# A change to a kernel

A Trainium2 kernel in raw Bass. Each change is traced through the code before it is run; then its result is given, and at the end why.

## The inputs

From the reference program:

~~~python
kernel_name = 'mk_conv_preact_d2_conv_nchw384_r4_25cd39'
_drawn_inputs = setup_inputs
def setup_inputs(seed: int=0):
    np.random.seed(seed)
    _w = jnp.asarray
    def _rec_inputs():
        import jax
        import jax.numpy as jnp
        _gk = jax.random.key(seed)
        x = -0.0002221 + 1 * jax.random.normal(jax.random.fold_in(_gk, 1), (16, 96, 16, 16), jnp.float32)
        return x
    x = _rec_inputs()
    def _L0_conv_setup():
        import jax, jax.numpy as jnp
        import numpy as np
        from jax import lax
        NUM_HEADS = 8
        EPS = 1e-12
        def _l2norm(t):
            n = jnp.sqrt(jnp.sum(t * t, axis=-1, keepdims=True))
            return t / jnp.maximum(n, EPS)
        key = jax.random.key(seed)
        k1, k2, k3, k4 = jax.random.split(key, 4)
        b, c, h, w = (16, 96, 16, 16)
        x = jax.random.normal(k1, (b, c, h, w), dtype=jnp.float32)
        w_qkv = jax.random.normal(k2, (3 * c, c), dtype=jnp.float32) * (1.0 / np.sqrt(c))
        w_dw = jax.random.normal(k3, (3 * c, 1, 3, 3), dtype=jnp.float32) * (1.0 / 3.0)
        w_proj = jax.random.normal(k4, (c, c), dtype=jnp.float32) * (1.0 / np.sqrt(c))
        temperature = jnp.ones((1, NUM_HEADS, 1, 1), dtype=jnp.float32)
        return {'x': x, 'w_qkv': w_qkv, 'w_dw': w_dw, 'w_proj': w_proj, 'temperature': temperature}
    _L0_conv_all = _L0_conv_setup()
    _L0_conv_in = {k: v for k, v in _L0_conv_all.items() if k in ('w_qkv', 'w_dw', 'w_proj', 'temperature')}
    del _L0_conv_all
    def _L1_conv_setup():
        import jax, jax.numpy as jnp
        import numpy as np
        B, C, H, W = (32, 96, 28, 28)
        E, HID, K = (4, 96, 2)
        key = jax.random.key(seed)
        ks = jax.random.split(key, 5)
        x = jax.random.normal(ks[0], (B, C, H, W), jnp.float32)
        gate_w = jax.random.normal(ks[1], (C, E), jnp.float32) * 0.02
        gate_b = jnp.zeros((E,), jnp.float32)
        w1 = jax.random.normal(ks[2], (E, HID, C), jnp.float32) * 0.02
        b1 = jnp.zeros((E, HID), jnp.float32)
        w2 = jax.random.normal(ks[3], (E, C, HID), jnp.float32) * 0.02
        b2 = jnp.zeros((E, C), jnp.float32)
        return {'x': x, 'gate_w': gate_w, 'gate_b': gate_b, 'w1': w1, 'b1': b1, 'w2': w2, 'b2': b2}
    _L1_conv_all = _L1_conv_setup()
    _L1_conv_in = {k: v for k, v in _L1_conv_all.items() if k in ('gate_w', 'gate_b', 'w1', 'b1', 'w2', 'b2')}
    del _L1_conv_all
    return {'x': x, 'L0_conv_w_qkv': _L0_conv_in['w_qkv'], 'L0_conv_w_dw': _L0_conv_in['w_dw'], 'L0_conv_w_proj': _L0_conv_in['w_proj'], 'L0_conv_temperature': _L0_conv_in['temperature'], 'L1_conv_gate_w': _L1_conv_in['gate_w'], 'L1_conv_gate_b': _L1_conv_in['gate_b'], 'L1_conv_w1': _L1_conv_in['w1'], 'L1_conv_b1': _L1_conv_in['b1'], 'L1_conv_w2': _L1_conv_in['w2'], 'L1_conv_b2': _L1_conv_in['b2']}
def setup_inputs(seed=0):
    import zlib
    import numpy as np
    out = dict(_drawn_inputs(seed))
    spreads = {'L0_conv_temperature': (1.0, 0.6),
     'L1_conv_gate_b': (0.0, 0.8),
     'L1_conv_b1': (0.0, 0.335),
     'L1_conv_b2': (0.0, 0.1)}
    factors = {'L1_conv_gate_w': 8.0}
    for name, (base, spread) in spreads.items():
        noise = np.random.default_rng([zlib.crc32(name.encode()), seed]).standard_normal(out[name].shape)
        drawn = base * np.exp(spread * noise) if base else spread * noise
        out[name] = jnp.asarray(drawn.astype(out[name].dtype))
    for name, factor in factors.items():
        out[name] = (out[name] * factor).astype(out[name].dtype)
    return out
~~~

## The kernel

This version passes the check below. Parts that the changes do not touch are left out, as marked.

~~~python
from contextlib import ExitStack
import concourse.bass as bass
from concourse import mybir
ALU = mybir.AluOpType
ACT = mybir.ActivationFunctionType
AX = mybir.AxisListType
F32 = mybir.dt.float32
F16 = mybir.dt.float16
BF16 = mybir.dt.bfloat16
B, C, H, W = 16, 96, 16, 16
HW = H * W
PAIRS = B // 2
T = 2 * HW
TILES = T // 128
TAPS = 9
HEADS = 8
D = C // HEADS
GROUP = C // 32
EXPERTS = 4
ED = EXPERTS * C
MT = ED // 128
QK = 2 * C
GN_EPS = 1e-5
L2_EPS = 1e-12
X_SCALE = 16.0
W_SCALE = 16.0
TINY = 1e-20
URANK = 6
U = 2 * URANK
VP = W + 2
VLEN = H * VP
PACKS = 6
NT = PAIRS * TILES
EARLY = 4 * TILES
HT = PAIRS * MT
CHAIN_COLS = [(0, 2), (2, 6), (6, 10), (10, 20), (20, 24), (24, 28), (28, 30), (30, 32)]
TURN_CHAIN = {0: 1, 1: 2, 3: 3, 5: 4, 7: 5}
X_CHAIN = [0, 1, 1, 2, 2, 3, 3, 3]
Y_CHAIN = [3, 3, 4, 4, 5, 5, 6, 7]
STATS_BEFORE = [1, 3, 5, 10, 12, 14, 15, 16]
RELU_DVE = (2, 5, 14, 17)
CONSTS = [("ident", 128), ("avg", C), ("dev", C), ("head", C), ("slot", D), ("tri", 16),
          ("sel", 2), ("part", 3)]
CONST_AT = {}
# ... lines 45 to 48 left out
CONST_W = _at
def build(nc, x, w_qkv, w_dw, w_proj, temperature, gate_w, gate_b, w1, b1, w2, b2, consts, out):
    ctx = ExitStack()
    with ctx:
        def sb(name, shape, dt=F32):
            return ctx.enter_context(nc.sbuf_tensor(name, shape, dt))
        def sem(name):
            return ctx.enter_context(nc.semaphore(name))
# ... lines 57 to 81 left out
        v_taps = sb("v_taps", [C, TAPS])
# ... lines 83 to 111 left out
        x_b = [sb(f"x_b{p}", [128, *grid], F16) for p in range(2)]
        x_c = [sb(f"x_c{p}", [C, *grid[1:]], F16) for p in range(2)]
        x_lo = [sb(f"x_lo{p}", [C, *grid], F16) for p in range(2)]
        v_acc = [sb(f"v_acc{p}", [C, 2, VLEN]) for p in range(2)]
        qk_sb = sb("qk_sb", [128, TILES, QK])
        qk_sq = sb("qk_sq", [128, TILES, QK])
        sq_sum = sb("sq_sum", [128, 2, QK])
# ... lines 119 to 180 left out
        def ps(name, width=512):
            return ctx.enter_context(nc.psum_tensor(name, [128, width], F32))
# ... lines 183 to 187 left out
        mix_ps = ps("mix_ps")
# ... lines 189 to 193 left out
        MEAN, DEVI, VAR = 0, 32, 64
        SQ, RK = QK, QK + 4
        COUNT, BIAS = 0, 64
        def logit_ps(p):
            if p < 4:
                return small_ps[:, 96 + 16 * p:112 + 16 * p]
            return mix_ps[:, QK + 16 * (p - 4):QK + 16 * (p - 3)]
        in_w = sem("in_w")
        in_dw = sem("in_dw")
        in_late = sem("in_late")
# ... lines 204 to 228 left out
        norm_done = sem("norm_done")
# ... lines 230 to 238 left out
        tap_done = sem("tap_done")
# ... lines 240 to 258 left out
        out_done = sem("out_done")
# ... lines 260 to 264 left out
        logit_free = sem("logit_free")
# ... lines 266 to 292 left out
        def wait(eng, s, value):
            if value > 0:
                eng.wait_ge(s, value)
# ... lines 296 to 304 left out
        def v_window(dy, dx):
            at = (1 + dy) * VP + 2 + dx
            return v_ps[0:C, :].rearrange("c (b s) -> c b s", b=2)[:, :, at:at + VLEN]
# ... lines 308 to 375 left out
        def _(eng):
            eng.dma_start(cst[:, :], consts).then_inc(in_c, 16)
            def copy_late():
                eng.wait_ge(late_T, 1)
                eng.copy(w1_hi[:, :, :], mix_ps[0:C, 0:ED].rearrange("p (m d) -> p m d", m=MT)).then_inc(late_set, 1)
                eng.copy(wprojT[:, :], out_ps[0:C, 0:C])
                for m in range(MT):
# ... lines 383 to 385 left out
            def high_weights(g):
                eng.wait_ge(wc_full, g + 1)
                eng.copy(w_a[0:C, 3 * g:3 * g + 3, :], wc[:, 3 * g:3 * g + 3, :]).then_inc(wc_hi_set, 1)
            def centre_tap(i):
                eng.wait_ge(v_ready, i + 1)
                wait(eng, out_done, i - 1)
                if i == 0:
                    eng.wait_ge(prep, 6)
                eng.activation(v_acc[i % 2][:, :, :], v_window(0, 0), ACT.Copy, scale=v_taps[:, 4:5])\
                   .then_inc(v_init, 1)
            def take_qk(i, b):
                eng.wait_ge(tile_done, TILES * i + 2 * b + 2)
                wait(eng, gram_done, i)
                src = qk_ps[b][:, 0:2 * QK].rearrange("p (t o) -> p t o", t=2)
                eng.copy(qk_sb[:, 2 * b:2 * b + 2, :], src)
                eng.activation(qk_sq[:, 2 * b:2 * b + 2, :], src, ACT.Square).then_inc(qk_taken, 1)
            def square_dev(k):
                lo, hi = CHAIN_COLS[k]
                eng.wait_ge(mean_ready, k + 1)
                eng.activation(dev2[:, lo:hi], small_ps[0:C, DEVI + lo:DEVI + hi], ACT.Square).then_inc(dev_ready, 1)
            def normalise(i):
                p = i % 2
                eng.wait_ge(norm_done, X_CHAIN[i] + 1)
                wait(eng, lo_mid, i - 1)
                for b in range(2):
                    a = eng.activation(xs[p][:, b * HW:(b + 1) * HW], x_sb[:, i, b * HW:(b + 1) * HW], ACT.Identity,
                                       scale=rstd[:, 2 * i + b:2 * i + b + 1], bias=shift[:, 2 * i + b:2 * i + b + 1])
                a.then_inc(xs_ready, 1)
                eng.wait_ge(xs_ready, i + 1)
                wait(eng, tile_done, 4 * (i - 1))
                if i < 2:
                    eng.wait_ge(pads_set, i + 1)
# ... lines 418 to 430 left out
            def heads_exp(a):
                eng.wait_ge(max_ready, a + 1)
                for b in range(2):
                    e = eng.activation(sc_exp[:, b, :], sc_qk[:, b, :], ACT.Exp, bias=neg_max[:, b:b + 1],
                                       accum_out=sc_sum[:, b:b + 1])
                e.then_inc(exp_ready, 1)
            def take_mix(a):
                eng.wait_ge(mix_done, a + 1)
                wait(eng, out_done, a)
                eng.copy(mix_sb[:, :, :], mix_ps[0:C, 0:QK].rearrange("p (b o) -> p b o", b=2)).then_inc(mix_ready, 1)
            def normalise2(i):
                at = 16 + 2 * i
                eng.wait_ge(norm_done, Y_CHAIN[i] + 1)
                wait(eng, gate_done, i - 3)
                wait(eng, xn2_lo_ready, i - 3)
                for b in range(2):
                    a = eng.activation(xn2[i % 4][:, b * HW:(b + 1) * HW], x_sb[:, i, b * HW:(b + 1) * HW],
                                       ACT.Identity, scale=rstd[:, at + b:at + b + 1], bias=shift[:, at + b:at + b + 1])
                a.then_inc(xn2_ready, 1)
                eng.wait_ge(xn2_ready, i + 1)
                eng.copy(xn2_hi[:, i, :], xn2[i % 4][:, :]).then_inc(xn2_hi_ready, 1)
            def relu(h):
                m, n = h // MT, h % MT
                eng.wait_ge(hid_done, h + 1)
                eng.activation(hidden[:, m, n, :], hid_ps[h % 4], ACT.Relu, bias=b1_scaled[:, n:n + 1])\
                   .then_inc(hid_by_act, 1)
            def gate_exps(c):
                eng.wait_ge(g_in_ready, c + 1)
                eng.activation(g_exp[:, chunk(c), :], g_in[:, chunk(c), :], ACT.Exp).then_inc(g_exp_ready, 1)
            def top_exps(c):
                eng.wait_ge(top_diff_ready, c + 1)
                eng.activation(top_exp[:, chunk(c)], top_diff[:, chunk(c)], ACT.Exp).then_inc(top_exp_ready, 1)
# ... lines 463 to 471 left out
            high_weights(1)
            high_weights(2)
            for i in range(PAIRS):
                if i > 0:
                    take_qk(i - 1, 1)
                centre_tap(i)
                if i == 0:
                    square_dev(TURN_CHAIN[i])
                if i + 1 < PAIRS:
                    normalise(i + 1)
                if i > 0 and i in TURN_CHAIN:
                    square_dev(TURN_CHAIN[i])
                if i + 1 < PAIRS:
                    shift_high(i + 1)
                    shift_low(i + 1)
                else:
                    normalise2(i - 4)
                take_qk(i, 0)
                if 4 <= i < PAIRS - 1:
                    normalise2(i - 4)
                if i == 0:
                    copy_late()
                else:
                    heads_exp(i - 1)
                    take_mix(i - 1)
            normalise2(4)
            take_qk(7, 1)
            relu(0)
            square_dev(6)
            gate_exps(0)
            normalise2(5)
            relu(1)
            heads_exp(7)
            relu(3)
            relu(4)
            take_mix(7)
            normalise2(6)
            relu(6)
            square_dev(7)
            for h in (7, 8, 9, 10):
                relu(h)
            normalise2(7)
            top_exps(0)
            relu(11)
            relu(12)
            relu(13)
            gate_exps(1)
# ... lines 519 to 530 left out
        def _(eng):
# ... lines 532 to 540 left out
            def low_parts(i):
                p = i % 2
                eng.wait_ge(hi_mid, i + 1)
                wait(eng, tile_done, 4 * (i - 1))
                eng.tensor_tensor(inner(x_lo[p], 1), xs[p][:, :].rearrange("c (b h w) -> c b h w", b=2, w=W),
                                  inner(x_a[p], 1), ALU.subtract).then_inc(lo_mid, 1)
            def low_xn2(i):
                eng.wait_ge(xn2_hi_ready, i + 1)
                eng.tensor_tensor(xn2_lo[:, i, :], xn2[i % 4][:, :], xn2_hi[:, i, :], ALU.subtract)\
                   .then_inc(xn2_lo_ready, 1)
            def sum_squares(a):
                sq = qk_sq[:, :, :].rearrange("p (b h) o -> p b h o", b=2)
                eng.wait_ge(qk_taken, 2 * a + 2)
                eng.tensor_tensor(sq_sum[:, :, :], sq[:, :, 0, :], sq[:, :, 1, :], ALU.add).then_inc(sq_ready, 1)
            def head_rnorm(a):
                eng.wait_ge(norm2_ready, a + 1)
                eng.tensor_tensor(rnorm[:, :], norm2[:, :], minus_half[:, 0:4], ALU.pow).then_inc(rnorm_ready, 1)
            def root(k):
                lo, hi = CHAIN_COLS[k]
                eng.wait_ge(eps_ready, k + 1)
                eng.tensor_tensor(rstd[:, lo:hi], var_eps[:, lo:hi], minus_half[:, 0:hi - lo], ALU.pow)\
                   .then_inc(rstd_ready, 1)
            eng.wait_ge(ones_set, 2)
            root(0)
            low_parts(0)
            for i in range(PAIRS):
                if i == 0:
                    root(TURN_CHAIN[i])
                    low_parts(i + 1)
                    continue
                sum_squares(i - 1)
                if i + 1 < PAIRS:
                    low_parts(i + 1)
                head_rnorm(i - 1)
                if i in TURN_CHAIN:
                    root(TURN_CHAIN[i])
                if i >= 4:
                    low_xn2(i - 4)
            sum_squares(7)
            head_rnorm(7)
            root(6)
            low_xn2(4)
            gate_beaten(eng, 0)
            low_xn2(5)
            low_xn2(6)
            root(7)
            low_xn2(7)
            steps = [0]
            def step(ins):
# ... lines 590 to 602 left out
            step(eng.tensor_tensor(bias_d[:, :], bias_a[:, :], bias_b[:, :], ALU.add))
            eng.tensor_tensor(bias_u[:, :], bias_d[:, :], bias_c[:, :], ALU.add).then_inc(bias_ready, 1)
        @block.tensor
        def _(eng):
# ... lines 607 to 658 left out
            def norm_means(k, gates):
                lo, hi = CHAIN_COLS[k]
                eng.wait_ge(mv_ready, k + 1)
                wait(eng, norm_done, k)
                wait(eng, logit_free, gates)
                if k == 0:
                    eng.wait_ge(in_c, 16)
                eng.matmul(small_ps[0:C, MEAN + lo:MEAN + hi], const("avg", C), mv[:, lo:hi, 0], start=True, stop=True)
                eng.matmul(small_ps[0:C, DEVI + lo:DEVI + hi], const("dev", C), mv[:, lo:hi, 0], start=True, stop=True)\
                   .then_inc(mean_ready, 1)
            def norm_vars(k):
                lo, hi = CHAIN_COLS[k]
                eng.wait_ge(vd_ready, k + 1)
                eng.matmul(small_ps[0:C, VAR + lo:VAR + hi], const("avg", C), var_dev[:, lo:hi], start=True, stop=True)\
                   .then_inc(var_ready, 1)
            def project_v(i):
                p = i % 2
                eng.wait_ge(hi_mid, i + 1)
                eng.wait_ge(lo_mid, i + 1)
                wait(eng, tap_done, 8 * i)
                if i == 0:
                    eng.wait_ge(wv_set, 2)
                    eng.wait_ge(v_zero, 1)
                for b in range(2):
                    to = v_bank[b][0:C, VP:VP + VLEN].rearrange("c (h w) -> c h w", w=VP)[:, :, 2:VP]
                    for n, (wt, xt) in enumerate(((wv_hi, x_a), (wv_lo, x_a), (wv_hi, x_lo))):
                        mm = eng.matmul(to, wt[:, :], inner(xt[p], 1)[:, b], start=(n == 0), stop=(n == 2))
                mm.then_inc(v_ready, 1)
            def gram(a):
                eng.wait_ge(qk_taken, 2 * a + 2)
                wait(eng, rk_taken, a)
                for b in range(2):
                    for h in range(2):
                        eng.matmul(sc_ps[0:C, b * C:(b + 1) * C], qk_sb[:, 2 * b + h, 0:C],
                                   qk_sb[:, 2 * b + h, C:QK], start=(h == 0), stop=(h == 1))
            def norms(a):
                eng.wait_ge(sq_ready, a + 1)
                if a == 0:
                    eng.wait_ge(ones_set, 2)
                for b in range(2):
                    for kind in range(2):
                        at = SQ + 2 * kind + b
                        mm = eng.matmul(sc_ps[0:C, at:at + 1], sq_sum[:, b, kind * C:(kind + 1) * C],
                                        ones[:, 0:1], start=True, stop=True)
                mm.then_inc(gram_done, 1)
            def spread_rk(a):
                eng.wait_ge(diag_ready, a + 1)
                eng.matmul(sc_ps[0:C, RK:RK + 2 * D], const("head", C), k_diag[:, :, :].rearrange("p b e -> p (b e)"),
                           start=True, stop=True).then_inc(rk_done, 1)
            def mix_heads(a):
                eng.wait_ge(attn_ready, a + 1)
                if a == 0:
                    eng.wait_ge(late_set, 2)
                    eng.wait_ge(w1_lo_set, 1)
                if a == PAIRS - 1:
                    eng.wait_ge(logit_free, 5)
                for b in range(2):
                    mm = eng.matmul(mix_ps[0:C, b * C:(b + 1) * C], attn[:, b, :], wprojT[:, :], start=True, stop=True)
                mm.then_inc(mix_done, 1)
            def apply_mix(a):
                eng.wait_ge(mix_ready, a + 1)
                eng.wait_ge(tap_done, 8 * (a + 1))
                wait(eng, x1_done, a)
                for b in range(2):
                    mm = eng.matmul(out_ps[0:C, b * HW:(b + 1) * HW], mix_sb[:, b, :],
                                    v_acc[a % 2][:, b, :].rearrange("c (h w) -> c h w", w=VP)[:, :, 0:W],
                                    start=True, stop=True)
                mm.then_inc(out_done, 1)
            def gate(p, chains, mixes):
                eng.wait_ge(xn2_ready, p + 1)
                wait(eng, logit_free, p)
                if p < 4:
                    eng.wait_ge(norm_done, chains)
                else:
                    eng.wait_ge(mix_ready, mixes)
                for t in range(TILES):
                    mm = eng.matmul(logit_ps(p)[:, 4 * t:4 * t + 4], xn2[p % 4][:, t * 128:(t + 1) * 128],
                                    gate_w_sb[:, :], start=True, stop=True)
                mm.then_inc(gate_done, 1)
            def first(h):
                m, n = h // MT, h % MT
                if h >= 4:
                    wait_hidden_taken(eng, h - 4)
                elif h < 2:
                    eng.wait_ge(qk_taken, 2 * PAIRS - 1 + h)
                else:
                    eng.wait_ge(tap_done, 8 * PAIRS)
                if n == 0:
                    eng.wait_ge(xn2_lo_ready, m + 1)
                to = hid_ps[h % 4]
                eng.matmul(to, w1_hi[:, n, :], xn2_hi[:, m, :], start=True, stop=False)
                eng.matmul(to, w1_lo[:, n, :], xn2_hi[:, m, :], start=False, stop=False)
                eng.matmul(to, w1_hi[:, n, :], xn2_lo[:, m, :], start=False, stop=True).then_inc(hid_done, 1)
# ... lines 752 to 756 left out
            keep_warm(6)
            project_v(0)
            for i in range(PAIRS):
                a = i - 1
                conv_taps(i, 0, 0, TAPS)
                if a >= 0:
                    gram(a)
                if i in TURN_CHAIN:
                    norm_means(TURN_CHAIN[i], max(0, i - 4))
                if i == 0:
                    conv_taps(i, 1, 0, 3)
                    norm_vars(TURN_CHAIN[i])
                    conv_taps(i, 1, 3, TAPS)
                else:
                    conv_taps(i, 1, 0, TAPS)
                if a >= 0:
                    norms(a)
                if i > 0 and i in TURN_CHAIN:
                    norm_vars(TURN_CHAIN[i])
                conv_taps(i, 2, 0, TAPS)
                conv_taps(i, 3, 0, 3)
                if a >= 0:
                    spread_rk(a)
                conv_taps(i, 3, 3, TAPS)
                if i == 0:
                    prepare_late()
                if i >= 4:
                    gate(i - 4, {4: 4, 5: 5, 6: 5, 7: 6}[i], 0)
                if a >= 0:
                    mix_heads(a)
                if i + 1 < PAIRS:
                    project_v(i + 1)
                if a >= 0:
                    apply_mix(a)
            first(0)
            gram(7)
            norm_means(6, 4)
            norms(7)
            first(1)
            norm_vars(6)
            first(2)
            spread_rk(7)
            first(3)
            gate(4, 0, 7)
            first(4)
            mix_heads(7)
            first(5)
            apply_mix(7)
            gate(5, 0, 8)
            first(6)
            gate(6, 0, 8)
            norm_means(7, 4)
            first(7)
            norm_vars(7)
            for h in (8, 9, 10, 11):
                first(h)
            gate(7, 0, 8)
            for h in (12, 13, 14):
                first(h)
            def turn_u(n):
                for s in range(8):
                    mm = eng.transpose(uT_bank[n][0:U, :].bitcast(BF16)[:, s * 128:(s + 1) * 128],
# ... lines 819 to 825 left out
            for h in (15, 16, 17, 18):
                first(h)
            eng.wait_ge(present_ready, 1)
            eng.wait_ge(norm_done, 8)
            both = present[:, 2, :, :]
            eng.matmul(small_ps[0:U, COUNT:COUNT + 2 * EXPERTS], ones[:, 0:U], both.rearrange("p r e -> p (r e)"),
                       start=True, stop=True)
# ... lines 833 to 848 left out
            def second(i):
                if i == 0:
                    eng.wait_ge(mix_ready, PAIRS)
                    eng.wait_ge(logit_free, PAIRS)
                elif i == 1:
                    wait_hidden_taken(eng, HT - 1)
# ... lines 855 to 893 left out
        def _(eng):
# ... lines 895 to 938 left out
            def prep_w1():
                eng.wait_ge(in_late, 16 * 8)
                eng.tensor_reduce(max_w1[:, :], w1_sb[:, :, :], AX.X, ALU.max, apply_absolute_value=True)
                eng.tensor_reduce(abs_b1[:, :], b1_sb[:, :].unsqueeze(2), AX.X, ALU.max, apply_absolute_value=True)\
                   .then_inc(w1_step, 1)
                eng.wait_ge(w1_step, 1)
                eng.scalar_tensor_tensor(out=w1_top[:, :], in0=abs_b1[:, :], scalar=1.0 / 1024, in1=max_w1[:, :],
                                         op0=ALU.mult, op1=ALU.max).then_inc(w1_step, 1)
                eng.wait_ge(w1_step, 2)
                eng.tensor_scalar(w1_row_max[:, :], w1_top[:, :], TINY, None, ALU.max).then_inc(w1_step, 1)
                eng.wait_ge(w1_step, 3)
                eng.reciprocal(w1_scale[:, :], w1_row_max[:, :])
                eng.tensor_scalar(w1_back[:, :], w1_row_max[:, :], 1.0 / X_SCALE, None, ALU.mult)\
                   .then_inc(w1_step, 1)
                eng.wait_ge(w1_step, 4)
                eng.scalar_tensor_tensor(out=b1_scaled[:, :], in0=b1_sb[:, :], scalar=X_SCALE, in1=w1_scale[:, :],
                                         op0=ALU.mult, op1=ALU.mult)
                eng.tensor_tensor(w1_scaled[:, :, :], w1_sb[:, :, :],
                                  w1_scale[:, :].unsqueeze(2).broadcast_to([128, MT, C]), ALU.mult)\
                   .then_inc(w1_step, 1)
# ... lines 959 to 962 left out
            def prep_late():
                for b in range(2):
                    s = eng.tensor_scalar(floors[:, :, b], row_scale[:, 0:2], L2_EPS * X_SCALE, None, ALU.mult)
                s.then_inc(floors_set, 1)
                eng.wait_ge(floors_set, 1)
                eng.tensor_tensor(floors[:, :, :], floors[:, :, :], floors[:, :, :], ALU.mult).then_inc(floors_set, 1)
                eng.tensor_tensor(temp_own[:, :], temp_all[:, :],
                                  const("head", C).rearrange("p (h e) -> p h e", e=D)[:, :, 0], ALU.mult)\
                   .then_inc(temp_ready, 1)
                eng.wait_ge(temp_ready, 1)
                eng.tensor_reduce(temp_sb[:, :], temp_own[:, :], AX.X, ALU.add).then_inc(temp_ready, 1)
                eng.wait_ge(temp_ready, 2)
                eng.wait_ge(floors_set, 2)
                eng.tensor_copy(ident_bf[:, :], const("ident", 128))
# ... lines 977 to 980 left out
            def x_stats(i):
                eng.wait_ge(in_x[i], 16)
                image_stats(i, 2 * i)
            def x1_stats(i):
                eng.wait_ge(x1_done, i + 1)
                image_stats(i, 16 + 2 * i)
            def channel_means(k):
                eng.wait_ge(stats_done, STATS_BEFORE[k])
                for at in range(*CHAIN_COLS[k]):
                    s = eng.bn_aggr(mv[:, at, :], stats[:, at, :])
                s.then_inc(mv_ready, 1)
            def add_dev(k):
                lo, hi = CHAIN_COLS[k]
                eng.wait_ge(mv_ready, k + 1)
                eng.wait_ge(dev_ready, k + 1)
                eng.tensor_tensor(var_dev[:, lo:hi], mv[:, lo:hi, 1], dev2[:, lo:hi], ALU.add).then_inc(vd_ready, 1)
            def add_eps(k):
                lo, hi = CHAIN_COLS[k]
                eng.wait_ge(var_ready, k + 1)
                eng.tensor_scalar(var_eps[:, lo:hi], small_ps[0:C, VAR + lo:VAR + hi], GN_EPS, X_SCALE ** -2,
                                  ALU.add, ALU.mult).then_inc(eps_ready, 1)
            def make_shift(k):
                lo, hi = CHAIN_COLS[k]
                eng.wait_ge(rstd_ready, k + 1)
                eng.scalar_tensor_tensor(out=shift[:, lo:hi], in0=small_ps[0:C, MEAN + lo:MEAN + hi], scalar=-1.0,
                                         in1=rstd[:, lo:hi], op0=ALU.mult, op1=ALU.mult).then_inc(norm_done, 1)
            OUTER = [(dy, dx) for dy in (-1, 0, 1) for dx in (-1, 0, 1) if (dy, dx) != (0, 0)]
            def taps(i, lo, hi):
                if lo == 0:
                    eng.wait_ge(v_init, i + 1)
                for n in range(lo, hi):
                    dy, dx = OUTER[n]
                    t = 3 * (dy + 1) + dx + 1
                    wait(eng, tap_done, 8 * i + n)
                    eng.scalar_tensor_tensor(out=v_acc[i % 2][:, :, :], in0=v_window(dy, dx), scalar=v_taps[:, t:t + 1],
                                             in1=v_acc[i % 2][:, :, :], op0=ALU.mult, op1=ALU.add).then_inc(tap_done, 1)
            def add_mix(a):
                eng.wait_ge(out_done, a + 1)
                eng.tensor_tensor(x_sb[:, a, :], x_sb[:, a, :], out_ps[0:C, :], ALU.add).then_inc(x1_done, 1)
            def head_norms(a):
                eng.wait_ge(gram_done, a + 1)
                eng.tensor_tensor(norm2[:, :], sc_ps[0:C, SQ:SQ + 4], floors[:, :, :].rearrange("p k b -> p (k b)"),
                                  ALU.max).then_inc(norm2_ready, 1)
            def head_scores(a):
                eng.tensor_tensor(masked[:, :, :], sc_ps[0:C, 0:2 * C].rearrange("p (b e) -> p b e", b=2),
                                  const("head", C).unsqueeze(1).broadcast_to([C, 2, C]), ALU.mult)\
                   .then_inc(masked_set, 1)
                eng.wait_ge(masked_set, a + 1)
                eng.tensor_reduce(picked[:, :, :], masked[:, :, :].rearrange("p b (h e) -> p b e h", h=HEADS),
                                  AX.X, ALU.add).then_inc(picked_set, 1)
            def head_factors(a):
                eng.wait_ge(rnorm_ready, a + 1)
                eng.tensor_tensor(k_diag[:, :, :], const("slot", C).unsqueeze(1).broadcast_to([C, 2, D]),
                                  rnorm[:, 2:4].unsqueeze(2).broadcast_to([C, 2, D]), ALU.mult)\
                   .then_inc(diag_ready, 1)
                eng.tensor_scalar(q_fac[:, :], rnorm[:, 0:2], temp_sb[:, 0:1], None, ALU.mult).then_inc(qfac_set, 1)
            def head_max(a):
                eng.wait_ge(rk_done, a + 1)
                eng.wait_ge(picked_set, a + 1)
                eng.tensor_tensor(sc_k[:, :, :], picked[:, :, :],
                                  sc_ps[0:C, RK:RK + 2 * D].rearrange("p (b e) -> p b e", b=2), ALU.mult)\
                   .then_inc(rk_taken, 1)
                eng.wait_ge(rk_taken, a + 1)
                eng.wait_ge(qfac_set, a + 1)
                wait(eng, exp_ready, a)
                eng.tensor_tensor(sc_qk[:, :, :], sc_k[:, :, :], q_fac[:, :].unsqueeze(2).broadcast_to([C, 2, D]),
                                  ALU.mult).then_inc(score_set, 1)
                eng.wait_ge(score_set, a + 1)
                eng.tensor_reduce(neg_max[:, :], sc_qk[:, :, :], AX.X, ALU.max, negate=True).then_inc(max_ready, 1)
            def head_attn(a):
                eng.wait_ge(exp_ready, a + 1)
                eng.reciprocal(sc_rec[:, :], sc_sum[:, :]).then_inc(rec_set, 1)
                eng.wait_ge(rec_set, a + 1)
                wait(eng, mix_done, a)
                for b in range(2):
                    s = eng.scalar_tensor_tensor(out=attn[:, b, :].rearrange("p (h e) -> p h e", h=HEADS),
                                                 in0=sc_exp[:, b, :].unsqueeze(1).broadcast_to([C, HEADS, D]),
                                                 scalar=sc_rec[:, b:b + 1],
                                                 in1=const("head", C).rearrange("p (h e) -> p h e", h=HEADS),
                                                 op0=ALU.mult, op1=ALU.mult)
                s.then_inc(attn_ready, 1)
            def take_logits(p):
                eng.wait_ge(gate_done, p + 1)
                eng.scalar_tensor_tensor(
                    out=logits[:, p, :, :], in0=logit_ps(p).rearrange("p (t e) -> p t e", t=TILES),
                    scalar=1.0 / X_SCALE, in1=gate_b_sb[:, :].unsqueeze(1).broadcast_to([128, TILES, EXPERTS]),
                    op0=ALU.mult, op1=ALU.add).then_inc(logit_free, 1)
            def relu(h):
                m, n = h // MT, h % MT
                eng.wait_ge(hid_done, h + 1)
                eng.tensor_scalar(hidden[:, m, n, :], hid_ps[h % 4], b1_scaled[:, n:n + 1], 0.0, ALU.add, ALU.max)\
                   .then_inc(hid_by_dve, 1)
# ... lines 1073 to 1077 left out
            def gate_logits(c):
                t = chunk(c)
                flat = logits[:, :, :, :].rearrange("p i t e -> p (i t) e")[:, t, :]
                eng.wait_ge(logit_free, EARLY // TILES if c == 0 else PAIRS)
                step(eng.tensor_reduce(g_max[:, t], flat, AX.X, ALU.max))
                eng.tensor_tensor(g_in[:, t, :], flat, g_max[:, t].unsqueeze(2).broadcast_to(list(flat.shape)),
                                  ALU.subtract).then_inc(g_in_ready, 1)
            def gate_compare(c):
                t = chunk(c)
                every = [128, t.stop - t.start, EXPERTS, EXPERTS]
                score_j = g_exp[:, t, :].unsqueeze(2).broadcast_to(every)
                score_e = g_exp[:, t, :].unsqueeze(3).broadcast_to(every)
                eng.wait_ge(g_exp_ready, c + 1)
                eng.tensor_tensor(beats[:, t, :, :], score_j, score_e, ALU.is_gt)
                eng.tensor_tensor(ties[:, t, :].rearrange("p t (e j) -> p t e j", e=EXPERTS), score_j, score_e,
                                  ALU.is_equal).then_inc(compared, 1)
            def gate_rank(c):
                t = chunk(c)
                eng.wait_ge(compared, 3 * c + 3)
                step(eng.tensor_reduce(rank[:, t, :], beaten[:, t, :].rearrange("p t (e j) -> p t e j", e=EXPERTS),
                                       AX.X, ALU.add))
            def gate_present(c):
                t = chunk(c)
                eng.tensor_scalar(chosen[:, 0, t, :], rank[:, t, :], 0.0, None, ALU.is_equal)
                step(eng.tensor_scalar(chosen[:, 1, t, :], rank[:, t, :], 1.0, None, ALU.is_equal))
                step(eng.tensor_reduce(present[:, c, :, :], chosen[:, :, t, :].rearrange("p r t e -> p r e t"),
                                       AX.X, ALU.max))
                if c == 1:
                    eng.tensor_tensor(present[:, 2, :, :], present[:, 0, :, :], present[:, 1, :, :], ALU.max)\
                       .then_inc(present_ready, 1)
            def gate_scores(c):
                t = chunk(c)
                n = t.stop - t.start
                step(eng.tensor_reduce(g_sum[:, t], g_exp[:, t, :], AX.X, ALU.add))
                step(eng.reciprocal(g_rec[:, t], g_sum[:, t]))
                step(eng.tensor_tensor(g_prob[:, t, :], g_exp[:, t, :],
                                       g_rec[:, t].unsqueeze(2).broadcast_to([128, n, EXPERTS]), ALU.mult))
                step(eng.tensor_tensor(top_all[:, :, t, :], chosen[:, :, t, :],
                                       g_prob[:, t, :].unsqueeze(1).broadcast_to([128, 2, n, EXPERTS]), ALU.mult))
                step(eng.tensor_reduce(top[:, :, t], top_all[:, :, t, :], AX.X, ALU.add))
                eng.tensor_tensor(top_diff[:, t], top[:, 1, t], top[:, 0, t], ALU.subtract).then_inc(top_diff_ready, 1)
# ... lines 1119 to 1143 left out
            make_shift(0)
            scale_weights()
            prep_weights()
            for i in range(PAIRS):
                if i == 0:
                    x_stats(1)
                    x_stats(2)
                elif i == 1:
                    x_stats(3)
                    x_stats(4)
                    low_w1()
                else:
                    add_mix(i - 2)
                    x1_stats(i - 2)
                    if i == 2:
                        x_stats(5)
                        x_stats(6)
                    if i == 3:
                        x_stats(7)
                if i in TURN_CHAIN:
                    channel_means(TURN_CHAIN[i])
                if i == 0:
                    taps(i, 0, 1)
                    add_dev(1)
                    taps(i, 1, 2)
                    add_eps(1)
                    taps(i, 2, 4)
                    make_shift(1)
                    prep_w1()
                    taps(i, 4, 6)
                    prep_late()
                    taps(i, 6, 8)
                    continue
                taps(i, 0, 2)
                if i in TURN_CHAIN:
                    add_dev(TURN_CHAIN[i])
                taps(i, 2, 4)
                head_norms(i - 1)
                head_scores(i - 1)
                if i in TURN_CHAIN:
                    add_eps(TURN_CHAIN[i])
                taps(i, 4, 5)
                head_factors(i - 1)
                if i in TURN_CHAIN:
                    make_shift(TURN_CHAIN[i])
                taps(i, 5, 6)
                head_max(i - 1)
                taps(i, 6, 7)
                head_attn(i - 1)
                taps(i, 7, 8)
                if i >= 4:
                    take_logits(i - 4)
            add_mix(6)
            x1_stats(6)
            channel_means(6)
            gate_logits(0)
            head_norms(7)
            add_dev(6)
            head_scores(7)
            add_eps(6)
            head_factors(7)
            gate_compare(0)
            head_max(7)
            make_shift(6)
            relu(2)
            head_attn(7)
            take_logits(4)
            gate_rank(0)
            relu(5)
            gate_present(0)
            add_mix(7)
            x1_stats(7)
            channel_means(7)
            take_logits(5)
            take_logits(6)
            add_dev(7)
            add_eps(7)
            gate_scores(0)
            make_shift(7)
            gate_weights(0)
            gate_parts(0)
            take_logits(7)
# ... lines 1226 to 1243 left out
            def mix(i):
                wait(eng, y_done, i - 1)
                for m in range(MT):
                    wait_hidden_taken(eng, MT * i + m)
# ... lines 1248 to 1289 left out
_INS = ["x", "L0_conv_w_qkv", "L0_conv_w_dw", "L0_conv_w_proj", "L0_conv_temperature", "L1_conv_gate_w",
        "L1_conv_gate_b", "L1_conv_w1", "L1_conv_b1", "L1_conv_w2", "L1_conv_b2"]
def kernel(**inputs):
# ... lines 1293 to 1298 left out
    for name, a in named:
        arrays[f"in_{name}"] = a
        args.append(nc.dram_tensor(f"in_{name}", a.shape, mybir.dt.from_np(a.dtype), kind="ExternalInput").ap())
    out = nc.dram_tensor("out_0", (B, C, H, W), F32, kind="ExternalOutput").ap()
# ... lines 1303 to 1306 left out
~~~

## The check

Each version is built for the chip and then run in the instruction-level simulator with its race detector on. The run must end, and the outputs must be finite and agree with the reference within bounds. A version can fail by a data race, a semaphore race, a deadlock, NaN or inf, wrong values, a read of memory that it has not written, or a refusal by the build. The simulator fills memory that was never written with NaN and refuses most reads of bytes that still belong to an earlier tile.

## Change 1, to the kernel above

~~~diff
--- before.py
+++ after.py
@@ -33,11 +33,11 @@
 NT = PAIRS * TILES
 EARLY = 4 * TILES
 HT = PAIRS * MT
-CHAIN_COLS = [(0, 2), (2, 6), (6, 10), (10, 20), (20, 24), (24, 28), (28, 30), (30, 32)]
-TURN_CHAIN = {0: 1, 1: 2, 3: 3, 5: 4, 7: 5}
+CHAIN_COLS = [(0, 2), (2, 6), (6, 10), (10, 16), (16, 20), (20, 24), (24, 28), (28, 30), (30, 32)]
+TURN_CHAIN = {0: 1, 1: 2, 3: 3, 4: 4, 6: 5}
 X_CHAIN = [0, 1, 1, 2, 2, 3, 3, 3]
-Y_CHAIN = [3, 3, 4, 4, 5, 5, 6, 7]
-STATS_BEFORE = [1, 3, 5, 10, 12, 14, 15, 16]
+Y_CHAIN = [4, 4, 5, 5, 6, 6, 7, 8]
+STATS_BEFORE = [1, 3, 5, 9, 10, 12, 14, 15, 16]
 RELU_DVE = (2, 5, 14, 17)
 CONSTS = [("ident", 128), ("avg", C), ("dev", C), ("head", C), ("slot", D), ("tri", 16),
           ("sel", 2), ("part", 3)]
@@ -472,47 +472,53 @@
             high_weights(1)
             high_weights(2)
             for i in range(PAIRS):
+                centre_tap(i)
                 if i > 0:
                     take_qk(i - 1, 1)
-                centre_tap(i)
                 if i == 0:
                     square_dev(TURN_CHAIN[i])
                 if i + 1 < PAIRS:
                     normalise(i + 1)
+                if i >= 2:
+                    take_mix(i - 2)
                 if i > 0 and i in TURN_CHAIN:
                     square_dev(TURN_CHAIN[i])
                 if i + 1 < PAIRS:
                     shift_high(i + 1)
                     shift_low(i + 1)
-                else:
-                    normalise2(i - 4)
                 take_qk(i, 0)
-                if 4 <= i < PAIRS - 1:
-                    normalise2(i - 4)
+                if i >= 5:
+                    normalise2(i - 5)
                 if i == 0:
                     copy_late()
-                else:
+                if i == PAIRS - 1:
+                    normalise2(3)
+                if i >= 1:
                     heads_exp(i - 1)
-                    take_mix(i - 1)
-            normalise2(4)
             take_qk(7, 1)
+            take_mix(6)
             relu(0)
             square_dev(6)
-            gate_exps(0)
-            normalise2(5)
             relu(1)
+            relu(3)
+            normalise2(4)
             heads_exp(7)
-            relu(3)
+            square_dev(7)
             relu(4)
             take_mix(7)
+            relu(5)
+            relu(6)
+            gate_exps(0)
+            relu(7)
+            normalise2(5)
+            square_dev(8)
+            relu(8)
             normalise2(6)
-            relu(6)
-            square_dev(7)
-            for h in (7, 8, 9, 10):
-                relu(h)
+            relu(9)
+            relu(10)
+            relu(11)
             normalise2(7)
             top_exps(0)
-            relu(11)
             relu(12)
             relu(13)
             gate_exps(1)
@@ -563,27 +569,27 @@
             eng.wait_ge(ones_set, 2)
             root(0)
             low_parts(0)
-            for i in range(PAIRS):
-                if i == 0:
-                    root(TURN_CHAIN[i])
-                    low_parts(i + 1)
-                    continue
+            root(1)
+            low_parts(1)
+            for i in range(1, PAIRS):
                 sum_squares(i - 1)
                 if i + 1 < PAIRS:
                     low_parts(i + 1)
                 head_rnorm(i - 1)
                 if i in TURN_CHAIN:
                     root(TURN_CHAIN[i])
-                if i >= 4:
-                    low_xn2(i - 4)
+                if i >= 5:
+                    low_xn2(i - 5)
             sum_squares(7)
             head_rnorm(7)
             root(6)
+            low_xn2(3)
+            root(7)
             low_xn2(4)
             gate_beaten(eng, 0)
+            root(8)
             low_xn2(5)
             low_xn2(6)
-            root(7)
             low_xn2(7)
             steps = [0]
             def step(ins):
@@ -710,8 +716,6 @@
                 if a == 0:
                     eng.wait_ge(late_set, 2)
                     eng.wait_ge(w1_lo_set, 1)
-                if a == PAIRS - 1:
-                    eng.wait_ge(logit_free, 5)
                 for b in range(2):
                     mm = eng.matmul(mix_ps[0:C, b * C:(b + 1) * C], attn[:, b, :], wprojT[:, :], start=True, stop=True)
                 mm.then_inc(mix_done, 1)
@@ -757,62 +761,68 @@
             keep_warm(6)
             project_v(0)
             for i in range(PAIRS):
-                a = i - 1
                 conv_taps(i, 0, 0, TAPS)
-                if a >= 0:
-                    gram(a)
+                if i >= 2:
+                    mix_heads(i - 2)
+                if i >= 1:
+                    gram(i - 1)
                 if i in TURN_CHAIN:
-                    norm_means(TURN_CHAIN[i], max(0, i - 4))
+                    norm_means(TURN_CHAIN[i], max(0, i - 5))
                 if i == 0:
                     conv_taps(i, 1, 0, 3)
                     norm_vars(TURN_CHAIN[i])
                     conv_taps(i, 1, 3, TAPS)
                 else:
                     conv_taps(i, 1, 0, TAPS)
-                if a >= 0:
-                    norms(a)
+                    norms(i - 1)
+                if i >= 2:
+                    apply_mix(i - 2)
                 if i > 0 and i in TURN_CHAIN:
                     norm_vars(TURN_CHAIN[i])
                 conv_taps(i, 2, 0, TAPS)
                 conv_taps(i, 3, 0, 3)
-                if a >= 0:
-                    spread_rk(a)
+                if i >= 1:
+                    spread_rk(i - 1)
                 conv_taps(i, 3, 3, TAPS)
                 if i == 0:
                     prepare_late()
-                if i >= 4:
-                    gate(i - 4, {4: 4, 5: 5, 6: 5, 7: 6}[i], 0)
-                if a >= 0:
-                    mix_heads(a)
+                if i >= 5:
+                    gate(i - 5, {5: 5, 6: 6, 7: 6}[i], 0)
                 if i + 1 < PAIRS:
                     project_v(i + 1)
-                if a >= 0:
-                    apply_mix(a)
             first(0)
+            mix_heads(6)
             gram(7)
-            norm_means(6, 4)
+            norm_means(6, 3)
+            first(1)
             norms(7)
-            first(1)
+            apply_mix(6)
             norm_vars(6)
             first(2)
+            first(3)
             spread_rk(7)
-            first(3)
-            gate(4, 0, 7)
             first(4)
+            gate(3, 7, 0)
+            norm_means(7, 4)
+            first(5)
             mix_heads(7)
-            first(5)
+            norm_vars(7)
+            first(6)
             apply_mix(7)
+            first(7)
+            gate(4, 0, 8)
+            first(8)
+            norm_means(8, 4)
             gate(5, 0, 8)
-            first(6)
+            first(9)
+            norm_vars(8)
+            first(10)
             gate(6, 0, 8)
-            norm_means(7, 4)
-            first(7)
-            norm_vars(7)
-            for h in (8, 9, 10, 11):
-                first(h)
+            first(11)
+            first(12)
+            first(13)
             gate(7, 0, 8)
-            for h in (12, 13, 14):
-                first(h)
+            first(14)
             def turn_u(n):
                 for s in range(8):
                     mm = eng.transpose(uT_bank[n][0:U, :].bitcast(BF16)[:, s * 128:(s + 1) * 128],
@@ -826,7 +836,7 @@
             for h in (15, 16, 17, 18):
                 first(h)
             eng.wait_ge(present_ready, 1)
-            eng.wait_ge(norm_done, 8)
+            eng.wait_ge(norm_done, 9)
             both = present[:, 2, :, :]
             eng.matmul(small_ps[0:U, COUNT:COUNT + 2 * EXPERTS], ones[:, 0:U], both.rearrange("p r e -> p (r e)"),
                        start=True, stop=True)
@@ -1144,82 +1154,84 @@
             make_shift(0)
             scale_weights()
             prep_weights()
-            for i in range(PAIRS):
-                if i == 0:
-                    x_stats(1)
-                    x_stats(2)
-                elif i == 1:
-                    x_stats(3)
-                    x_stats(4)
+            x_stats(1)
+            x_stats(2)
+            channel_means(1)
+            taps(0, 0, 1)
+            add_dev(1)
+            taps(0, 1, 2)
+            add_eps(1)
+            taps(0, 2, 4)
+            make_shift(1)
+            prep_w1()
+            taps(0, 4, 6)
+            prep_late()
+            taps(0, 6, 8)
+            x_stats(3)
+            x_stats(4)
+            channel_means(2)
+            for i in range(1, PAIRS):
+                taps(i, 0, 2)
+                if i == 1:
                     low_w1()
-                else:
-                    add_mix(i - 2)
-                    x1_stats(i - 2)
-                    if i == 2:
-                        x_stats(5)
-                        x_stats(6)
-                    if i == 3:
-                        x_stats(7)
-                if i in TURN_CHAIN:
-                    channel_means(TURN_CHAIN[i])
-                if i == 0:
-                    taps(i, 0, 1)
-                    add_dev(1)
-                    taps(i, 1, 2)
-                    add_eps(1)
-                    taps(i, 2, 4)
-                    make_shift(1)
-                    prep_w1()
-                    taps(i, 4, 6)
-                    prep_late()
-                    taps(i, 6, 8)
-                    continue
-                taps(i, 0, 2)
+                taps(i, 2, 4)
                 if i in TURN_CHAIN:
                     add_dev(TURN_CHAIN[i])
-                taps(i, 2, 4)
+                taps(i, 4, 5)
                 head_norms(i - 1)
                 head_scores(i - 1)
                 if i in TURN_CHAIN:
                     add_eps(TURN_CHAIN[i])
-                taps(i, 4, 5)
+                taps(i, 5, 6)
                 head_factors(i - 1)
+                taps(i, 6, 8)
                 if i in TURN_CHAIN:
                     make_shift(TURN_CHAIN[i])
-                taps(i, 5, 6)
                 head_max(i - 1)
-                taps(i, 6, 7)
+                if i >= 2:
+                    add_mix(i - 2)
+                    x1_stats(i - 2)
                 head_attn(i - 1)
-                taps(i, 7, 8)
-                if i >= 4:
-                    take_logits(i - 4)
-            add_mix(6)
-            x1_stats(6)
+                if i == 1:
+                    x_stats(5)
+                if i == 2:
+                    x_stats(6)
+                    x_stats(7)
+                if i + 1 in TURN_CHAIN:
+                    channel_means(TURN_CHAIN[i + 1])
+                if i >= 5:
+                    take_logits(i - 5)
             channel_means(6)
-            gate_logits(0)
             head_norms(7)
             add_dev(6)
             head_scores(7)
+            add_mix(6)
+            x1_stats(6)
+            head_factors(7)
             add_eps(6)
-            head_factors(7)
-            gate_compare(0)
+            channel_means(7)
             head_max(7)
             make_shift(6)
             relu(2)
             head_attn(7)
-            take_logits(4)
-            gate_rank(0)
-            relu(5)
-            gate_present(0)
+            add_dev(7)
+            take_logits(3)
+            gate_logits(0)
+            add_eps(7)
             add_mix(7)
             x1_stats(7)
-            channel_means(7)
+            channel_means(8)
+            make_shift(7)
+            take_logits(4)
+            gate_compare(0)
+            add_dev(8)
             take_logits(5)
+            add_eps(8)
+            gate_rank(0)
+            gate_present(0)
+            make_shift(8)
+            gate_scores(0)
             take_logits(6)
-            add_dev(7)
-            add_eps(7)
-            gate_scores(0)
-            make_shift(7)
             gate_weights(0)
             gate_parts(0)
             take_logits(7)
~~~

### Trace

1. Hunks in order.
- Constants: nine chains instead of eight; chain 3 is (10,16), chain 4 (16,20); `TURN_CHAIN`, `Y_CHAIN`, `STATS_BEFORE` renumbered. Touches `mv`, `rstd`, `shift`, `small_ps`, `stats_done`, `norm_done`.
- ScalarE: `centre_tap(i)` moves ahead of `take_qk(i - 1, 1)`; `take_mix` lags by two; `normalise2` lags by five; the tail is reordered and gains `relu(5)` and `square_dev(8)`.
- GpSimd: `low_xn2` lags by five; `root(8)` added.
- `mix_heads`: the `logit_free` 5 wait is removed (`mix_ps`).
- TensorE: `mix_heads(i - 2)`, `apply_mix(i - 2)`, `gate(i - 5)`; tail reordered.
- `norm_done` 8 becomes 9.
- VectorE: trip 0 peeled; `add_mix`, `x_stats`, `channel_means`, `take_logits` moved; tail reordered, `relu(5)` dropped there.

2. The moved `centre_tap(i)` against the moved `apply_mix`. `centre_tap` holds `wait(eng, out_done, i - 1)`, which protects `v_acc[i % 2]` from being overwritten before `apply_mix(i - 2)` reads it. `out_done` is raised only by `mm.then_inc(out_done, 1)` in `apply_mix`. Values by trip:
- i=0: value −1, no wait. i=1: value 0, no wait.
- i=2: `out_done >= 1`, so `apply_mix(0)` must complete.
- i=4: `out_done >= 3`; i=7: `out_done >= 6`.
In the passing version `apply_mix(0)` was issued at the end of TensorE trip 1. It now sits in trip 2, after `mix_heads(0)`, `gram(1)`, `conv_taps(2, 1, 0, TAPS)` and `norms(1)`. Question: does anything ahead of `apply_mix(0)` on TensorE need a ScalarE instruction that stands behind `centre_tap(2)`?

3. ScalarE order, run by hand.
- Trip 0: `centre_tap(0)`, `square_dev(1)`, `normalise(1)`, shifts, `take_qk(0, 0)`, `copy_late()`. `qk_taken` reaches 1.
- Trip 1: `centre_tap(1)`, `take_qk(0, 1)` (2), `normalise(2)`, `square_dev(2)`, shifts, `take_qk(1, 0)` (3), `heads_exp(0)`.
- Trip 2: `centre_tap(2)` first, then `take_qk(1, 1)` (would make 4), `normalise(3)`, `take_mix(0)` (would make `mix_ready` 1).
The waits are `eng.wait_ge` calls in one engine's instruction stream, and the Trainium skill, PSUM — Partial Sum Buffer, states that the ScalarE queue is strict FIFO. Nothing behind the `out_done >= 1` wait of `centre_tap(2)` starts until that wait is met.

4. TensorE trip 2, first link. After `conv_taps(2, 0, 0, TAPS)` and `mix_heads(0)` comes `gram(1)` with `eng.wait_ge(qk_taken, 2 * a + 2)`, that is 4. The printed increment is in `take_qk`: `.then_inc(qk_taken, 1)`, one per call. Step 3 gives three calls before `centre_tap(2)`. The fourth, `take_qk(1, 1)`, is behind it. `gram(1)` therefore stands at 3 of 4, and `apply_mix(0)` is later in the same stream. The loop is: `centre_tap(2)` needs `out_done` 1, `apply_mix(0)` follows `gram(1)`, `gram(1)` needs `take_qk(1, 1)`, which follows `centre_tap(2)`.

5. Second link, independent of the first. `apply_mix(0)` begins with `eng.wait_ge(mix_ready, a + 1)`, that is 1. `mix_ready` is raised in `take_mix` by `.then_inc(mix_ready, 1)`. The new ScalarE loop calls `take_mix(i - 2)` only `if i >= 2`, so the first call is in trip 2, behind `centre_tap(2)`. Even with `gram(1)` passed, `apply_mix(0)` would wait for `take_mix(0)`, which waits behind `centre_tap(2)`, which waits for `apply_mix(0)`. Both cycles come from program order and counts alone, so no timing avoids them.

6. Could another increment break the cycle? The count of `out_done` is tied to `apply_mix` by `add_mix`, `eng.wait_ge(out_done, a + 1)`, and by `take_mix`, `wait(eng, out_done, a)`: the value k means k mixes done. `second` and `last_second` are partly left out; they are defined after the loop and the printed start of `second` waits for `mix_ready >= PAIRS`, so they run behind the blocked point on TensorE in any case.

7. Is an earlier failure met in trips 0 and 1? Progress first.
- TensorE trip 1: `gram(0)` needs `qk_taken` 2; `take_qk(0, 1)` follows `centre_tap(1)`, which needs `v_ready` 2 from `project_v(1)` at the end of trip 0, itself needing `tap_done` 8. VectorE issues `taps(0, 6, 8)` in the peeled part; this is met.
- `norm_means(2, 0)` needs `mv_ready` 3 and `norm_done` 2: `channel_means(2)` and `make_shift(1)` are in the peeled part, with `stats_done` 5 after `x_stats(4)` (the first statistics call and `image_stats` are left out).
- `normalise(2)` needs `X_CHAIN[2] + 1 = 2`, met. `square_dev(2)`, `add_dev(2)`, `norm_vars(2)`, `add_eps(2)`, `root(2)`, `make_shift(2)` follow in order across trip 1; `norm_vars(2)` follows `norms(0)`, whose `sum_squares(0)` needs `qk_taken` 2.
- `spread_rk(0)` needs `head_factors(0)`, `heads_exp(0)` needs `head_max(0)`, `head_attn(0)` needs `heads_exp(0)`; no producer stands behind a wait on its consumer.
- `project_v(2)` needs `tap_done` 16, given by `taps(1, 6, 8)`, so `centre_tap(2)` passes `v_ready` 3 and reaches the `out_done` wait. `conv_taps` and the shift helpers are left out.

8. Races before the stall. `channel_means(2)` writes `mv[:, 6:10]`, disjoint from chain 1's columns 2:6 read by `norm_means(1)` and `add_dev(1)`. `norm_means(2)` writes `small_ps` behind `wait(eng, norm_done, k)`, after `make_shift(1)` has read it. `head_norms(0)` and `head_scores(0)` read `sc_ps` behind `gram_done` 1; `spread_rk(0)` writes it behind `diag_ready` 1, raised later on VectorE than `head_scores`, whose PSUM read is waited through `masked_set`. `mix_heads(0)` writes `mix_ps` behind `late_set` 2 and `w1_lo_set` 1, with `attn_ready` 1. `x_stats(5)` only reads `x_sb` behind `in_x[5]`. These accesses are each ordered by a printed wait.

9. Remaining places, all behind the stall.
- `STATS_BEFORE[3] = 9`: `channel_means(3)` stands at the end of VectorE trip 2, after five early statistics, `x_stats(5)`, `x1_stats(0)`, `x_stats(6)`, `x_stats(7)`: nine, matching.
- `relu(5)` moves to ScalarE while `RELU_DVE` still lists 5. It then raises `hid_by_act` instead of `hid_by_dve`; `wait_hidden_taken` is left out, so its effect is not settled by printed lines.
- The removed `logit_free` 5 wait: `gate(4, 0, 8)` now follows `mix_heads(7)` and waits `mix_ready` 8, so no logits sit in `mix_ps` while a mix is written.
- `first(0)` in the tail waits `qk_taken` 15, and `mix_heads(6)` writes `mix_ps` after `apply_mix(5)` has waited `mix_ready` 6.

10. Weighing. The cycle of steps 4 and 5 holds on every schedule and is reached in trip 2, after trips 0 and 1 that show ordered accesses and steady progress. The `relu(5)` mismatch is only possible and lies in the tail, which is never reached. The forecast is a hang with ScalarE waiting in `centre_tap(2)` for `out_done >= 1` and TensorE waiting in `gram(1)` for `qk_taken >= 4`.

Verdict before the run: it deadlocks (chance of passing: 1 in 100).

### Result

The version deadlocked.

~~~text
DeadlockException: Deadlock detected!
simulate(): machine quiescent with 7 timeline(s) still parked — deadlock:
  Core 0: ACT waits for PE, PE waits for ACT.
  Core 0: ACT is stuck at I-232 (Activation, kernel.py:394): out_done (Sem166) is 0 and must be >= 1. PE I-1011 (Matmult, kernel.py:727) would add 1, but comes 32 instructions after I-977, where PE is stuck; 7 more instructions would add to it.
  Core 0: PE is stuck at I-977 (EventSemaphore, just before kernel.py:698): qk_taken (Sem148) is 3 and must be >= 4. ACT I-236 (Activation, kernel.py:401) would add 1, but comes 3 instructions after I-232, where ACT is stuck; 12 more instructions would add to it.
  Core 0: PL is stuck at I-563 (TensorTensor, kernel.py:560): qk_taken (Sem148) is 3 and must be >= 4. ACT I-236 (Activation, kernel.py:401) would add 1, but comes 3 instructions after I-232, where ACT is stuck; 12 more instructions would add to it.
  Core 0: DVE is stuck at I-2201 (EventSemaphore, just before kernel.py:1025): v_init (Sem145) is 2 and must be >= 3. ACT I-232 (Activation, kernel.py:394) would add 1, but ACT is stuck at it; 5 more instructions would add to it.
  Core 0: SP is stuck at I-95 (EventSemaphore, just before kernel.py:333): hi_ready (Sem138) is 3 and must be >= 4. ACT I-247 (TensorCopy, kernel.py:424) would add 1, but comes 11 instructions after I-232, where ACT is stuck; 4 more instructions would add to it.
~~~

## Trying a fix

Steps 4 and 5: ACT wants `out_done` 1 in `centre_tap(2)`, PE wants `qk_taken` 4. The lag needs a third `v_acc`, waiting for `i - 2`. Hidden behind: `add_dev(7)` stands ahead of `take_logits(3)`, which `norm_means(7, 4)` needs; `RELU_DVE` still lists 5, likely miscounting `hid_by_dve`.

~~~diff
--- before.py
+++ after.py
@@ -39,5 +39,5 @@
 Y_CHAIN = [4, 4, 5, 5, 6, 6, 7, 8]
 STATS_BEFORE = [1, 3, 5, 9, 10, 12, 14, 15, 16]
-RELU_DVE = (2, 5, 14, 17)
+RELU_DVE = (2, 14, 17)
 CONSTS = [("ident", 128), ("avg", C), ("dev", C), ("head", C), ("slot", D), ("tri", 16),
           ("sel", 2), ("part", 3)]
@@ -113,5 +113,5 @@
         x_c = [sb(f"x_c{p}", [C, *grid[1:]], F16) for p in range(2)]
         x_lo = [sb(f"x_lo{p}", [C, *grid], F16) for p in range(2)]
-        v_acc = [sb(f"v_acc{p}", [C, 2, VLEN]) for p in range(2)]
+        v_acc = [sb(f"v_acc{p}", [C, 2, VLEN]) for p in range(3)]
         qk_sb = sb("qk_sb", [128, TILES, QK])
         qk_sq = sb("qk_sq", [128, TILES, QK])
@@ -389,8 +389,8 @@
             def centre_tap(i):
                 eng.wait_ge(v_ready, i + 1)
-                wait(eng, out_done, i - 1)
+                wait(eng, out_done, i - 2)
                 if i == 0:
                     eng.wait_ge(prep, 6)
-                eng.activation(v_acc[i % 2][:, :, :], v_window(0, 0), ACT.Copy, scale=v_taps[:, 4:5])\
+                eng.activation(v_acc[i % 3][:, :, :], v_window(0, 0), ACT.Copy, scale=v_taps[:, 4:5])\
                    .then_inc(v_init, 1)
             def take_qk(i, b):
@@ -726,5 +726,5 @@
                 for b in range(2):
                     mm = eng.matmul(out_ps[0:C, b * HW:(b + 1) * HW], mix_sb[:, b, :],
-                                    v_acc[a % 2][:, b, :].rearrange("c (h w) -> c h w", w=VP)[:, :, 0:W],
+                                    v_acc[a % 3][:, b, :].rearrange("c (h w) -> c h w", w=VP)[:, :, 0:W],
                                     start=True, stop=True)
                 mm.then_inc(out_done, 1)
@@ -1023,6 +1023,6 @@
                     t = 3 * (dy + 1) + dx + 1
                     wait(eng, tap_done, 8 * i + n)
-                    eng.scalar_tensor_tensor(out=v_acc[i % 2][:, :, :], in0=v_window(dy, dx), scalar=v_taps[:, t:t + 1],
-                                             in1=v_acc[i % 2][:, :, :], op0=ALU.mult, op1=ALU.add).then_inc(tap_done, 1)
+                    eng.scalar_tensor_tensor(out=v_acc[i % 3][:, :, :], in0=v_window(dy, dx), scalar=v_taps[:, t:t + 1],
+                                             in1=v_acc[i % 3][:, :, :], op0=ALU.mult, op1=ALU.add).then_inc(tap_done, 1)
             def add_mix(a):
                 eng.wait_ge(out_done, a + 1)
@@ -1215,6 +1215,6 @@
             relu(2)
             head_attn(7)
+            take_logits(3)
             add_dev(7)
-            take_logits(3)
             gate_logits(0)
             add_eps(7)
~~~

`centre_tap(i)` now needs only `apply_mix(i - 3)`, issued one trip earlier, and that is the last reader of the buffer it reuses. `take_logits(3)` now runs before `add_dev(7)` waits. The buffer adds 2304 bytes per partition, likely available. The remaining risk is in left-out lines: another use of `v_acc`, and how `wait_hidden_taken` and the later ReLU calls use `RELU_DVE`. The printed orders otherwise progress to the end, so a pass is likelier than not. Chance of passing: 82 in 100.

The patched version passed the check.

The run confirms that the edits together end with right values, and that a third `v_acc` fits; it was not run on a chip. The try says that the lag needs a third `v_acc`; that is too strong. By the printed code, moving `take_qk(i - 1, 1)` and `take_mix(i - 2)` ahead of `centre_tap(i)` would also break both cycles with two buffers (not run). The patch cures the cycle with no wait added and keeps the lag of two, for 2304 bytes per partition. It gives up `add_dev(7)` ahead of `take_logits(3)`. No run tested that swap or `RELU_DVE` alone; the latter guesses at the left-out `wait_hidden_taken`.

## Why change 1 failed

An engine passes its waits in program order, so a wait whose missing increments all stand behind a wait on the waiter's own later work is never met. The code's counts decide it. Before the change each ScalarE trip from trip 1 on closed with `take_mix(i - 1)`, and each TensorE trip from trip 1 on closed with `apply_mix(i - 1)`, so two buffers were enough. A chip would hang the same way, since the counts do not depend on timing (not run).

The trace in hindsight. Step 4 decided it, with step 3's count. Step 5's second cycle, through `mix_ready`, is not in the message, since TensorE stopped earlier; it holds by the code, and the `i - 2` wait removes it too. Steps 6 and 7 leaned on left-out lines; the deadlock message bears them out, with 1 + 7 = 8 increments of `out_done`, one per `apply_mix`, and both engines stopped in trip 2.

Step 9 left the `relu(5)` doubt open. The patched version drops 5 from `RELU_DVE` and passes, but no run kept it, so whether it was a fault stays open. Step 9 also missed a cycle in the tail, by the code: `norm_means(7, 4)` waits for `logit_free` 4 from `take_logits(3)`, which stood behind `add_dev(7)` on VectorE; `add_dev(7)` needs `square_dev(7)`, which needs `norm_means(7, 4)`. The stall hid it, and the swap in the patch breaks it.

To carry over. When a buffer's reader is delayed by a trip in a raw Bass pipeline, recount the writer's buffer-free wait against the new order on both engines. Either everything that the delayed reader needs from the writer's engine stands ahead of that wait, or the buffer gets another copy and the wait asks for one reader less. Then trace past the first stall, since it can hide another cycle.
